# A change to a kernel

A Trainium2 kernel in raw Bass. Each change is traced through the code before it is run; then its result is given, and at the end why.

## The inputs

From the reference program:

~~~python
kernel_name = 'mk_gnn_resnorm_d2_gnn_r32_9b8321'
~~~

The reference program's inputs, by name, type and shape:

~~~text
x: float32 [3125, 128]
src: int32 [103125]
dst: int32 [103125]
edge_type_8: int32 [103125]
edge_weight: float32 [103125]
L0_gnn_conv_w: float32 [3, 128, 128]
L0_gnn_conv_b: float32 [3, 128]
L0_gnn_lin_w: float32 [128, 512]
L0_gnn_lin_b: float32 [128]
L1_gnn_bases: float32 [4, 128, 128]
L1_gnn_w_comp: float32 [8, 4]
~~~

## The kernel

This version passes the check below. Parts that the changes do not touch are left out, as marked.

~~~python
import concourse.bass as bass
from concourse import mybir
from contextlib import ExitStack
def build_program(nc, x, src, dst, etype, eweight, conv_w, conv_b, lin_w, lin_b, bases, w_comp, out):
    fp32, bf16 = mybir.dt.float32, mybir.dt.bfloat16
    i32, u32 = mybir.dt.int32, mybir.dt.uint32
    ALU = mybir.AluOpType
    ACT = mybir.ActivationFunctionType
    AX = mybir.AxisListType
    ds = bass.ds
    P = 128
    N, D = x.shape
    E = src.shape[0]
    LAYERS = conv_w.shape[0]
    RELS, NB = w_comp.shape
    BLK = 125
    NBLK = N // BLK
    ROWL = E // BLK
    TILES = -(-E // P)
    TPB = 33
    BT = 3
    TB = TPB // BT
    GB = [0, 12, 24, TPB]
    DN = 64
    DH = 16
    SN = N - DN * DH
    NCHK = -(-SN // P)
    LNODES = SN - P * (NCHK - 1)
# ... lines 29 to 36 stand in the diff
    assert NCHK == DH + 1 and DN == 8 * QD and PAIRS == P * PG
    PADN = 4095
    assert N == NBLK * BLK and E == ROWL * BLK and 0 < LNODES <= P
    BW = 5
# ... lines 41 to 46 left out
    NSMP = E // SSTEP // BLK
    GRP = 4
    GN = GRP * BW
    NGRP = -(-(N // BW) // GRP)
    CH = 480
    GPC = CH // GN
    NCH = -(-N // CH)
    LASTG = NGRP - GPC * (NCH - 1)
    CW = [CH] * (NCH - 1) + [N - CH * (NCH - 1)]
    SW = [CH] * (NCH - 1) + [LASTG * GN]
    COFF = [CH * NBLK * c for c in range(NCH)]
# ... lines 58 to 60 left out
    WN = 48
    WBACK = 21
    LO = [P * j // TPB - WBACK for j in range(TPB)]
    MAGIC = 12582912.0
# ... lines 65 to 69 left out
    with ctx:
        def sb(name, shape, dt):
            return ctx.enter_context(nc.sbuf_tensor(name, shape, dt))
        def sem(name):
            return ctx.enter_context(nc.semaphore(name))
        ps = ctx.enter_context(nc.psum_tensor("ps", [P, 8, 512], fp32))
        arena = sb("arena", [P, ADJ], bf16)
# ... lines 77 to 96 left out
        def carve(byte, cols, dt, size):
            return arena[:, byte // 2:(byte + cols * size) // 2].bitcast(dt)
        dstP = carve(0, ROWL, i32, 4)
# ... lines 100 to 102 left out
        swin = carve(13056, UB * SSTEP, i32, 4).rearrange("p (b e) -> p b e", b=UB)
        swinf = carve(16384, UB * SSTEP, fp32, 4).rearrange("p (b e) -> p b e", b=UB)
        EW = UB * WIN
        dwin = carve(20480, EW, i32, 4).rearrange("p (b e) -> p b e", b=UB)
        ewin = carve(25600, EW, i32, 4).rearrange("p (b e) -> p b e", b=UB)
# ... lines 108 to 112 left out
        raws = [carve(72000 + 3584 * a, RAW, dt, 4).rearrange("p (b e) -> p b e", b=7)
                for a, dt in enumerate((i32, i32, i32, fp32))]
        rawf = [carve(86400 + 3584 * a, RAW, fp32, 4).rearrange("p (b e) -> p b e", b=7) for a in range(3)] + [raws[3]]
        edgeT = [carve(97280 + 3328 * a, TILES, dt, 4) for a, dt in enumerate((fp32, u32, fp32, fp32))]
# ... lines 117 to 124 left out
        uflat = arena[:, 50304 // 2:(50304 + 7168 + 16384) // 2]
        sT = [uflat[:, 1280 * a:1280 * (a + 1)] for a in range(2)]
        identb = arena[:, 47616 // 2:47616 // 2 + P]
        totals = carve(47872, 4, fp32, 4)
# ... lines 129 to 136 stand in the diff
        hot = [[uflat[:, 3584 + OHC * (2 * s + a):3584 + OHC * (2 * s + a + 1)].rearrange("p (j v t) -> p j v t", v=P, t=2)
                for a in range(2)] for s in range(SLOTS // 2)]
        iota_v = uflat[:, 2560:2560 + 2 * P].rearrange("p (v t) -> p v t", t=2)
        over = uflat[:, 2560 + 2 * P:2560 + 2 * P + 2 * NGRP].bitcast(fp32)
        above = [arena[:, 74000 // 2 + 500 * s:74000 // 2 + 500 * (s + 1)] for s in range(SLOTS)]
        RB = CH * NBLK * 2
        h_old = [carve(RB * l, N, fp32, 4) for l in range(LAYERS)]
        basesS = carve(12544, NB * D, fp32, 4).rearrange("p (b d) -> p b d", b=NB)
        srcI = carve(14592, TS, u32, 4)
# ... lines 146 to 160 stand in the diff
        carry = carve(118592, NB * P, fp32, 4)
        aggf = carve(120640, NB * P, fp32, 4).rearrange("p (b n) -> p b n", b=NB)
        aggD = carve(122688, NB * DN, fp32, 4).rearrange("p (b n) -> p b n", b=NB)
        bnst = carve(123712, UBT * 8, fp32, 4).rearrange("p (t s) -> p t s", t=UBT)
# ... lines 165 to 169 left out
        idxg = carve(124448, TPB, u32, 4)
        iota_w = carve(124608, CODES, fp32, 4)
# ... lines 172 to 177 left out
        x1rD = dinv_all[:, 0:DH * D].rearrange("p (s d) -> p s d", s=DH)
        hotD = dinv_all[:, DH * D:DH * D + 8 * BLK].rearrange("p (s i v) -> p s i v", s=2, i=4)
        MS = 4
        mov = hT[:, 0:MS * BT * NB * WN].rearrange("p (s i b w) -> p s i b w", s=MS, i=BT, b=NB)
        movD = u[:, :, :, :].rearrange("p s k d -> p (s k d)")[:, 0:2 * 8 * NB * CODES].bitcast(fp32).rearrange("p (s i b w) -> p s i b w", s=2, i=4, b=NB)
        H4 = 12544
        g_h = [carve(H4 * l, N, fp32, 4) for l in range(LAYERS)]
        g_hs = carve(H4 * 3, N, fp32, 4)
        g_iota = carve(H4 * 4, N, fp32, 4)
        g_hot = carve(H4 * 5, N, fp32, 4)
        G0 = H4 * 6
        g_dst, g_src, g_w, g_ty = [carve(G0 + 3328 * a, TILES, dt, 4) for a, dt in enumerate((fp32, u32, fp32, fp32))]
# ... lines 190 to 233 left out
        s_tot = sem("totals_ready")
# ... lines 235 to 237 left out
        s_adj = sem("adjacency_written")
# ... lines 239 to 244 left out
        s_agg = sem("aggregated")
# ... lines 246 to 261 left out
        s_stl = sem("window_starts_loaded")
        s_wpos = sem("window_starts_known")
        s_wraw = sem("node_windows_loaded")
        s_wflt = sem("node_windows_as_floats")
        s_nid = sem("node_numbers_made")
        s_wjob = sem("node_windows_transposed")
        s_wev = sem("node_windows_copied")
        s_rel = sem("coefficients_of_layer_done")
# ... lines 270 to 295 left out
        s_vch = sem("dve_chain")
# ... lines 297 to 332 left out
        GC = UBT * BLK
        GW = [min(N, GC * (c + 1)) - GC * c for c in range(NUB)]
# ... lines 335 to 352 left out
        def general_pool(pool):
# ... lines 354 to 358 left out
            for p in range(1, PASSES):
# ... lines 360 to 364 left out
                with pool.Fori(0, TILES) as t:
# ... lines 366 to 368 left out
                    nc.gpsimd.indirect_dma_start(out=g_rows[:, :], out_offset=None, in_=table,
                                                 in_offset=bass.IndirectOffsetOnAxis(ap=g_idx1[:, 0:1], axis=0)).then_inc(e_ga[p - 1], 16)
        def general_act(act):
            act.wait_ge(e_mm, TILES + 1)
            for c in range(NUB):
                ins = nc.scalar.activation(dinv_all[:, GC * c:GC * c + GW[c]], ps[:, c, 0:GW[c]], ACT.Sqrt, bias=onesf[:, 0:1])
# ... lines 375 to 382 left out
        def general_dve(dve, link):
# ... lines 384 to 394 left out
            def onehots(p):
                with dve.Fori(0, TILES) as t:
# ... lines 397 to 399 left out
                    if p <= LAYERS:
                        V.tensor_scalar(g_hot[:, :], g_iota[:, :], g_dst[:, ds(t, 1)], None, ALU.is_equal).then_inc(e_hot, 1)
                    else:
                        co = g_coef[:, ds(t, 1), p - 1 - LAYERS]
                        V.tensor_scalar(g_hot[:, :], g_iota[:, :], g_dst[:, ds(t, 1)], co, ALU.is_equal, ALU.mult).then_inc(e_hot, 1)
# ... lines 405 to 409 left out
            for l in range(LAYERS):
                link(V.tensor_copy(g_h[l][:, :], hT[:, :]))
                V.tensor_tensor(g_hs[:, :], hT[:, :], dinv_all[:, :], ALU.mult).then_inc(e_hs, 1)
# ... lines 413 to 419 left out
                for c in range(NUB):
                    w, at = GW[c], GC * c
# ... lines 422 to 424 left out
                    V.tensor_scalar(m, z, bias, 0.0, ALU.add, ALU.min).then_inc(e_min, 1)
# ... lines 426 to 428 left out
                    V.scalar_tensor_tensor(h, m, -1.0, h, ALU.add, ALU.add).then_inc(e_h, 1)
                    dve.wait_ge(e_h, NUB * l + c + 1)
            link(V.tensor_tensor(g_xb[0:BLK], g_xb[0:BLK], g_linb[0:BLK, None, :].broadcast_to([BLK, NBLK, D]), ALU.add))
            def take(n, j, into):
# ... lines 433 to 435 left out
                V.tensor_tensor(o, ps[0:BLK, 7, 0:nb * D].rearrange("p (s d) -> p s d", d=D), o, ALU.add).then_inc(e_lc, 1)
            def norm(r, v):
                for s in range(NBLK):
                    link(V.bn_stats(g_bn[0:BLK, 0:6], v[0:BLK, s, :]))
                    ins = V.bn_aggr(g_mv[0:BLK, s, :], g_bn[0:BLK, 0:6])
                    ins.then_inc(e_var, 1) if s == NBLK - 1 else link(ins)
                dve.wait_ge(e_std, r + 1)
                link(V.reciprocal(g_std[0:BLK, 0:NBLK], g_std[0:BLK, 0:NBLK]))
                for s in range(NBLK):
                    ins = V.tensor_scalar(v[0:BLK, s, :], v[0:BLK, s, :], g_mv[0:BLK, s, 0:1], g_std[0:BLK, s:s + 1], ALU.subtract, ALU.mult)
                    ins.then_inc((e_x1, e_y)[r], 1) if s == NBLK - 1 else link(ins)
# ... lines 447 to 453 left out
            for b in range(NB):
                onehots(1 + LAYERS + b)
                for c in range(NUB):
                    ins = V.tensor_copy(g_hs[:, GC * c:GC * c + GW[c]], ps[:, c, 0:GW[c]])
                    ins.then_inc(e_agg, 1)
# ... lines 459 to 462 left out
        def general_pe(pe):
# ... lines 464 to 507 left out
            for b in range(NB):
# ... lines 509 to 513 left out
                for j in range(NUB):
                    pe.wait_ge(e_lc, NUB * (1 + b) + j)
                    for q, s in enumerate(blocks_of(j)):
# ... lines 517 to 519 left out
        def _(sp):
            sp.dma_start(dstP[0:BLK, :], dst.rearrange("(p t) -> p t", t=ROWL)).then_inc(s_dst, 16)
            for a, arr in enumerate((dst, src, etype, eweight)):
                sp.dma_start(raws[a][:, 0:6, :], arr[0:BIG * P].rearrange("(b p e) -> p b e", p=P, e=P)).then_inc(s_raw[a], 16)
            sp.wait_ge(s_pad, 4)
            for a, arr in enumerate((dst, src, etype, eweight)):
                sp.dma_start(raws[a][0:TAILR - 1, 6, :], arr[BIG * P:E - LEFT].rearrange("(p e) -> p e", e=P)).then_inc(s_raw[a], 16)
                sp.dma_start(raws[a][TAILR - 1:TAILR, 6, 0:LEFT], arr[E - LEFT:E].rearrange("(p e) -> p e", e=LEFT)).then_inc(s_raw[a], 16)
            sp.dma_start(wst, conv_w.rearrange("l o i -> o l i")).then_inc(s_wl, 16)
            sp.dma_start(lst, lin_w).then_inc(s_wl, 16)
            with nc.allow_non_contiguous_dma(reason="three short columns"):
                sp.dma_start(convb[:, :], conv_b.rearrange("l d -> d l")).then_inc(s_wl, 16)
            sp.dma_start(compB[:, :], w_comp.rearrange("(o r) b -> o (r b)", o=1).broadcast_to([P, RELS * NB])).then_inc(s_wl, 16)
# ... lines 533 to 538 left out
            for a, t in enumerate((dlT, edgeT[1], edgeT[2], edgeT[3], edgeT[0])):
                sp.dma_start(edge_d[a], t[:, :]).then_inc(s_edst, 16)
            sp.wait_ge(s_dinvd, 16)
            with nc.allow_non_contiguous_dma(reason="a column per row block"):
# ... lines 543 to 553 stand in the diff
            sp.dma_start(h_old[0], hT[:, :]).then_inc(s_hs, 16)
            A0 = NCH * (LAYERS - 1)
            sp.wait_ge(s_edst, 80)
            sp.dma_start(srcI[:, :], edge_d[1][:, 0:TS]).then_inc(s_back[0], 16)
            sp.dma_start(dl[:, :], edge_d[0][:, 0:TS]).then_inc(s_back[0], 16)
            sp.dma_start(basesS[:, :, :], bases.rearrange("b i o -> i b o")).then_inc(s_back[0], 16)
            sp.dma_start(wE[:, 0:DC], edge_d[3][:, 0:DC]).then_inc(s_back[1], 16)
            sp.dma_start(tyE[:, 0:DC], edge_d[2][:, 0:DC]).then_inc(s_back[1], 16)
# ... lines 562 to 568 stand in the diff
            for j in range(NUB):
                b0, b1 = blocks_of(j)[0], blocks_of(j)[-1] + 1
                sp.wait_ge(s_x1, j + 1)
                sp.dma_start(x1_d[b0 * BLK:b1 * BLK, :].rearrange("(s p) d -> p s d", p=BLK), xb[0:BLK, b0:b1, :]).then_inc(s_x1d, 16)
# ... lines 573 to 576 left out
            with sp.If(covered == 1):
                sp.wait_ge(s_x1d, 16 * NUB)
                sp.dma_start(x1r[:, 0:NCHK - 1, :], x1_d[0:FULL, :].rearrange("(s p) d -> p s d", p=P)).then_inc(s_x1r, 16)
                sp.dma_start(x1r[0:LNODES, NCHK - 1, :], x1_d[FULL:SN, :]).then_inc(s_x1r, 16)
                sp.dma_start(x1rD[0:DN], x1_d[SN:N, :].rearrange("(s p) d -> p s d", p=DN)).then_inc(s_x1r, 16)
                sp.wait_ge(s_y, 1)
                sp.dma_start(out[0:P, :], ystage[:, 0, :]).then_inc(s_out, 16)
                out_w = out[SN:N, :].rearrange("(s p) d -> s p d", p=DN)
                with sp.Fori(1, NCHK - 1) as c:
                    sp.wait_ge(s_dy, c)
                    sp.dma_start(out_w[ds(c - 1, 1), :, :].rearrange("s p d -> (s p) d"), ystageD[0:DN, 0, :]).then_inc(s_dout, 16)
                    sp.wait_ge(s_y, c + 1)
                    sp.dma_start(out_v[ds(c, 1), :, :].rearrange("s p d -> (s p) d"), ystage[:, 0, :]).then_inc(s_out, 16)
                sp.wait_ge(s_dy, DH)
                sp.dma_start(out[N - DN:N, :], ystageD[0:DN, 0, :]).then_inc(s_dout, 16)
                sp.wait_ge(s_y, NCHK)
                sp.dma_start(out[FULL:SN, :], ystage[0:LNODES, 0, :]).then_inc(s_out, 16)
                sp.wait_ge(s_out, 16 * NCHK)
                sp.wait_ge(s_dout, 16 * DH)
# ... lines 596 to 598 left out
        def _(pool):
            for a in range(4):
                nc.gpsimd.memset(raws[a][:, 6, :], PADN if a == 0 else 0).then_inc(s_pad, 1)
            nc.gpsimd.iota(thr[:, :], pattern=[[BW, NBUK]], base=0, channel_multiplier=0, allow_small_or_imprecise_dtypes=True).then_inc(s_iota, 1)
            nc.gpsimd.iota(thr_g[:, :], pattern=[[BW * P, UB]], base=0, channel_multiplier=BW, allow_small_or_imprecise_dtypes=True).then_inc(s_iota, 1)
            nc.gpsimd.iota(iota_f[:, :], pattern=[[1, P]], base=0, channel_multiplier=-1, allow_small_or_imprecise_dtypes=True).then_inc(s_iota, 1)
            nc.gpsimd.iota(iota_v[:, :, :], pattern=[[1, P], [0, 2]], base=0, channel_multiplier=0, allow_small_or_imprecise_dtypes=True).then_inc(s_iota, 1)
            nc.gpsimd.iota(baseT[:, :], pattern=[[P, TILES]], base=0, channel_multiplier=0, allow_small_or_imprecise_dtypes=True).then_inc(s_iota, 1)
# ... lines 607 to 614 left out
            for b in range(UB):
                nc.gpsimd.indirect_dma_start(out=swin[:, b, :], out_offset=None, in_=edges_of[0],
                                             in_offset=bass.IndirectOffsetOnAxis(ap=idx_s[:, b:b + 1], axis=0)).then_inc(s_swin, 16)
            pool.wait_ge(s_idxw, 1)
            for b in range(UB):
                for a, win in enumerate((dwin, ewin)):
                    nc.gpsimd.indirect_dma_start(out=win[:, b, 0:WUSE], out_offset=None, in_=edges_of[a],
                                                 in_offset=bass.IndirectOffsetOnAxis(ap=idx_w[:, b:b + 1], axis=0)).then_inc(s_bwin, 16)
            for t in range(NUB + 1):
                if t < NUB:
# ... lines 625 to 627 left out
                    nc.gpsimd.tensor_tensor(wk, wk, u[0:BLK, b0:b0 + nb, 0, :], ALU.subtract).then_inc(s_r1, 1)
                if t >= 1:
                    b0, nb = blocks_of(t - 1)[0], len(blocks_of(t - 1))
                    pool.wait_ge(s_mid, t)
                    wk = work[0:BLK, (t - 1) % 3, 0:nb * D].rearrange("p (s d) -> p s d", d=D)
# ... lines 633 to 648 stand in the diff
            nc.gpsimd.iota(iota_w[:, :], pattern=[[1, CODES]], base=0, channel_multiplier=0, allow_small_or_imprecise_dtypes=True).then_inc(s_zero, 1)
            nc.gpsimd.memset(carry[:, :], 0.0).then_inc(s_zero, 1)
            pool.wait_ge(s_agg, NCH * (LAYERS - 1) + 6)
            nc.gpsimd.iota(iota_l[:, :], pattern=[[1, BLK]], base=0, channel_multiplier=0, allow_small_or_imprecise_dtypes=True).then_inc(s_zero, 1)
# ... lines 653 to 655 left out
            with pool.If(covered == 1):
                def gathers(c, first, count=TPB):
                    for g in range(sum(1 for a in GB if a < count)):
# ... lines 659 to 662 left out
                        nc.gpsimd.tensor_tensor(fst[:, 12:13], epst[:, 0:1], epst[:, 0:1], ALU.add).then_inc(s_pch, 1)
                        for j in range(GB[g], min(count, GB[g + 1])):
                            nc.gpsimd.indirect_dma_start(out=gat[:, j, :], out_offset=None, in_=x1_d,
                                                         in_offset=bass.IndirectOffsetOnAxis(ap=idxg[:, j:j + 1], axis=0)).then_inc(s_g[j // BT], 16)
# ... lines 667 to 673 left out
        def _(act):
            for a in range(3):
                act.wait_ge(s_raw[a], 48)
                nc.scalar.copy(rawf[a][:, 0:6, :], raws[a][:, 0:6, :]).then_inc(s_rawf, 1)
                nc.scalar.copy(rawf[a][0:TAILR, 6, :], raws[a][0:TAILR, 6, :]).then_inc(s_rawf, 1)
            n = 0
            def take(dest, rows, cols):
                nonlocal n
                act.wait_ge(s_job, n + 1)
                nc.scalar.copy(dest, ps[0:rows, n % 7, 0:cols]).then_inc(s_ev, 1)
# ... lines 684 to 694 left out
            for a in range(2):
                for q in range(3):
# ... lines 697 to 699 left out
                    for bb in range(nb):
                        ins = nc.scalar.copy(o[:, bb, :, :], ps[:, n % 7, 256 * bb:256 * bb + 256].rearrange("p (h g) -> p h g", h=2))
                        if bb == nb - 1:
                            ins.then_inc(s_ev, 1)
                        else:
                            ins.then_inc(s_ach, 1)
                    n += 1
            act.wait_ge(s_edst, 80)
            act.wait_ge(s_tot, 2)
            act.wait_ge(s_const, 6)
            act.wait_ge(s_ev, NJ)
            def write_block(c, i, slot):
# ... lines 712 to 714 left out
                at = i * (2 * GN) + slot * GN
                nc.scalar.copy(region[:, :, at:at + GN], ps[:, 3 + k % SLOTS, 0:GN * NBLK].rearrange("p (n s) -> p s n", s=NBLK), saturate=False).then_inc(s_ach, 1)
                counts = ps[:, 3 + k % SLOTS, 0:GN * NBLK]
                nc.scalar.activation(above[k % SLOTS], counts, ACT.Relu, bias=minus7[:, 0:1], accum_out=over[:, k:k + 1]).then_inc(s_adj, 1)
            def parts(l, t):
                if t < NUB:
                    b0, nb = blocks_of(t)[0], len(blocks_of(t))
                    act.wait_ge(s_uf, NUB * l + t + 1)
                    nc.scalar.copy(u[0:BLK, b0:b0 + nb, 0, :], work[0:BLK, t % 3, 0:nb * D].rearrange("p (s d) -> p s d", d=D)).then_inc(s_hi, 1)
                if 0 < t <= NUB:
                    b0, nb = blocks_of(t - 1)[0], len(blocks_of(t - 1))
                    act.wait_ge(s_r1, NUB * l + t)
                    nc.scalar.copy(u[0:BLK, b0:b0 + nb, 1, :], work[0:BLK, (t - 1) % 3, 0:nb * D].rearrange("p (s d) -> p s d", d=D)).then_inc(s_mid, 1)
            def exps(l, c):
                act.wait_ge(s_rd, 2 * NCH * l + 2 * c + 2)
# ... lines 730 to 735 left out
            for c in range(1, NCH):
# ... lines 737 to 740 left out
                for i in range(1, (GPC if c < NCH - 1 else LASTG) // 2):
                    for slot in range(2):
                        write_block(c, i, slot)
            write_block(NCH - 1, LASTG // 2, 0)
            for c in (NCH - 2, NCH - 1):
                exps(0, c)
# ... lines 747 to 753 stand in the diff
                for c in range(NCH):
                    exps(l, c)
            for j in range(NUB + 1):
# ... lines 757 to 760 left out
                if j > 0:
                    b0, nb = blocks_of(j - 1)[0], len(blocks_of(j - 1))
                    act.wait_ge(s_shift, j)
                    for q in range(b0, b0 + nb):
                        ins = nc.scalar.activation(xb[0:BLK, q, :], xb[0:BLK, q, :], ACT.Identity, bias=shift[0:BLK, q:q + 1], scale=rstd[0:BLK, q:q + 1])
                        ins.then_inc(s_x1, 1) if q == b0 + nb - 1 else ins.then_inc(s_ach, 1)
            act.wait_ge(s_flag, 1)
            covered = act.value_load(flag[0:1, 0:1], min_val=0, max_val=1)
            with act.If(covered == 1):
                act.wait_ge(s_zero, 4)
                nc.scalar.copy(ps[:, 4, 0:CODES], iota_w[:, :]).then_inc(s_iw, 1)
                def onehots(c, k):
                    for i in range(4):
                        ins = nc.scalar.activation(hotD[:, k % 2, i, :], iota_l[:, :], ACT.Abs, bias=nloD[:, ds(c * (4 * QD) + (4 * k + i), 1)])
                        if i == 3:
                            ins.then_inc(s_abs, 1)
                        else:
                            ins.then_inc(s_ach, 1)
                    act.wait_ge(s_abs, c * QD + (k + 1))
                    hq = hotD[:, k % 2, :, :].rearrange("p i v -> p (i v)")
                    nc.scalar.activation(hq, hq, ACT.Relu, bias=onesf[:, 0:1], scale=-1.0).then_inc(s_ho, 1)
# ... lines 782 to 790 stand in the diff
                            ins.then_inc(s_ach, 1)
                def root(c):
                    act.wait_ge(s_fv, c + 1)
                    nc.scalar.activation(fst[:, 8:9], fst[:, 7:8], ACT.Sqrt, bias=epst[:, 0:1]).then_inc(s_fs, 1)
                def root_dense(h):
                    act.wait_ge(s_dv, h + 1)
                    nc.scalar.activation(fstD[0:DN, 8:9], fstD[0:DN, 7:8], ACT.Sqrt, bias=epst[0:DN, 0:1]).then_inc(s_dsq, 1)
                def copy_dense(h):
                    act.wait_ge(s_dp, h + 1)
                    nc.scalar.copy(aggD[:, :, :].rearrange("p b n -> p (b n)"), ps[:, 5, 0:NB * DN]).then_inc(s_da, 1)
                def chunk(c, rank, half, following=True):
                    for k in range(QD):
                        if k == 0 and rank >= 2:
                            act.wait_ge(s_dp, c - 1)
                        evict(c, k, half)
                        if k < QD - 2:
                            onehots(c, k + 2)
                        elif following:
# ... lines 809 to 819 left out
                with act.Fori(1, DH // 2 - 1) as i:
# ... lines 821 to 832 left out
        def _(dve):
            chain = [0]
            def link(ins):
                chain[0] = chain[0] + 1
                ins.then_inc(s_vch, 1)
                dve.wait_ge(s_vch, chain[0])
# ... lines 839 to 871 left out
            V.scalar_tensor_tensor(baseT[:, 0:TS], dlT[:, 0:TS], float(WN), inT[:, 0:TS], ALU.is_lt, ALU.mult,
                                   accum_out=totals[:, 1:2]).then_inc(s_dl, 1)
# ... lines 874 to 880 left out
            V.scalar_tensor_tensor(swf[:, :, :], hif[:, :, :], float(-BLK), swf[:, :, :], ALU.mult, ALU.add).then_inc(s_win, 1)
# ... lines 882 to 884 left out
            V.scalar_tensor_tensor(hif[:, :, :], dwf[:, :, :], float(NBLK), hif[:, :, :], ALU.mult, ALU.add).then_inc(s_win, 1)
# ... lines 886 to 889 left out
            V.tensor_reduce(totals[:, 0:1], deg[:, :, :], AX.XY, ALU.add).then_inc(s_tot, 1)
            dve.wait_ge(s_tot, 1)
# ... lines 892 to 894 left out
            for k in range(1, BW):
                ins = V.tensor_tensor(nstart[:, :, k], nstart[:, :, k - 1], degc[:, :, k - 1], ALU.add)
                if k < BW - 1:
                    link(ins)
                else:
                    ins.then_inc(s_st, 1)
# ... lines 901 to 904 left out
            V.tensor_copy(flagf[:, 0:1], totals[:, 0:1]).then_inc(s_tot, 1)
            BANK0 = [0, 1, 2, 7, 0, 1, 2]
            def onehots(k, pair, first, groups=2):
                if not first:
                    dve.wait_ge(s_blk, k - (SLOTS - 2))
                for a in range(2):
                    w = (P, QW)[a]
                    codes = sT[a][:, ds(k * 8, 8 * groups)].rearrange("p (j t) -> p j t", t=2)
                    V.tensor_tensor(hot[pair][a][:, 0:GRP * groups, 0:w, :], iota_v[:, None, 0:w, :].broadcast_to([P, GRP * groups, w, 2]),
                                    codes[:, :, None, :].broadcast_to([P, GRP * groups, w, 2]), ALU.is_equal).then_inc(s_hot, 1)
            def scaled(l, t):
# ... lines 916 to 921 left out
                V.tensor_tensor(wk, ps[0:BLK, bank, 0:nb * D].rearrange("p (s d) -> p s d", d=D),
                                dinv_col[0:BLK, b0:b0 + nb, None].broadcast_to([BLK, nb, D]), ALU.mult).then_inc(s_uf, 1)
            def parts(l):
                for t in range(NUB + 2):
                    if t < NUB:
                        scaled(l, t)
                    if 1 <= t <= NUB:
# ... lines 929 to 932 left out
                        V.tensor_tensor(wk, wk, u[0:BLK, b0:b0 + nb, 0, :], ALU.subtract).then_inc(s_r1, 1)
                    if t >= 2:
# ... lines 935 to 938 left out
                        V.tensor_tensor(u[0:BLK, b0:b0 + nb, 2, :], wk, u[0:BLK, b0:b0 + nb, 1, :], ALU.subtract).then_inc(s_u, 1)
                dve.wait_ge(s_u, NUB * l + NUB)
            def post(l, c):
                w, at = CW[c], CH * c
                z, m = work[:, 0, 0:w], work[:, 1, 0:w]
                h = hT[:, at:at + w]
                b = convb[:, ds(l, 1)]
                dve.wait_ge(s_agg, NCH * l + c + 1)
                V.tensor_tensor(z, ps[:, agg_bank(l, c), 0:w], dinv_all[:, at:at + w], ALU.mult).then_inc(s_rd, 1)
                dve.wait_ge(s_rd, 2 * NCH * l + 2 * c + 1)
                V.tensor_scalar(m, z, b, 0.0, ALU.add, ALU.min).then_inc(s_rd, 1)
                dve.wait_ge(s_rd, 2 * NCH * l + 2 * c + 2)
                link(V.tensor_scalar(z, z, b, 0.0, ALU.add, ALU.max))
                link(V.tensor_tensor(h, h, z, ALU.add))
# ... lines 953 to 986 stand in the diff
                if i == 1:
                    dve.wait_ge(s_dinvl, 16)
                if 1 <= i <= NUB:
                    scaled(0, i - 1)
            dve.wait_ge(s_u, NUB)
            for c in range(1, NCH):
                for pair in range(2):
                    onehots(GPC * c + 2 * pair, pair, False)
                if c == 2:
                    dve.wait_ge(s_hs, 32)
# ... lines 997 to 1005 stand in the diff
                        onehots(i * SLOTS + (GPC * c + 2 * pair), pair, False)
            onehots(NGRP - 1, 0, False, groups=1)
            for c in (NCH - 2, NCH - 1):
                post(0, c)
            parts(1)
            dve.wait_ge(s_adj, NGRP)
            link(V.tensor_reduce(excess[:, :], over[:, :], AX.X, ALU.max))
            dve.wait_ge(s_hs, 48)
# ... lines 1014 to 1037 stand in the diff
            for t in range(NUB + 1):
                if t < NUB:
                    b0, nb = blocks_of(t)[0], len(blocks_of(t))
                    dve.wait_ge(s_lin, t + 1)
                    y = xb[0:BLK, b0:b0 + nb, :]
                    link(V.tensor_tensor(y, ps[0:BLK, 5 + t % 3, 0:nb * D].rearrange("p (s d) -> p s d", d=D), y, ALU.add))
                    for q in range(nb):
                        link(V.bn_stats(bnst[0:BLK, q, 0:6], xb[0:BLK, b0 + q, :]))
                    for q in range(nb):
                        ins = V.bn_aggr(mv[0:BLK, b0 + q, :], bnst[0:BLK, q, 0:6])
                        ins.then_inc(s_var, 1) if q == nb - 1 else link(ins)
                    dve.wait_ge(s_var, t + 1)
                if t > 0:
# ... lines 1051 to 1053 left out
                    V.scalar_tensor_tensor(shift[0:BLK, b0:b0 + nb], mv[0:BLK, b0:b0 + nb, 0], -1.0, rstd[0:BLK, b0:b0 + nb],
                                           ALU.mult, ALU.mult).then_inc(s_shift, 1)
# ... lines 1056 to 1060 left out
            with dve.If(covered == 1):
# ... lines 1062 to 1068 left out
                def moving(c, q, head, n=BT):
# ... lines 1070 to 1073 left out
                    for i in range(n):
                        ins = V.scalar_tensor_tensor(mov[:, q % MS, i, :, :], ps[:, 4:5, 0:WN].broadcast_to([P, NB, WN]),
# ... lines 1076 to 1078 left out
                        if i == n - 1:
                            ins.then_inc(s_m, 1)
                def quad(c, k, head):
                    if not head or k >= 2:
                        dve.wait_ge(s_sb, c * QD + (k - 1))
                    for i in range(4):
                        ins = V.scalar_tensor_tensor(movD[:, k % 2, i, :, :], ps[:, 4:5, 0:CODES].broadcast_to([P, NB, CODES]),
# ... lines 1086 to 1088 left out
                        if i == 3:
                            ins.then_inc(s_md, 1)
# ... lines 1091 to 1102 left out
                def stats_dense(h):
# ... lines 1104 to 1108 left out
                    V.bn_aggr(fstD[0:DN, 6:8], fstD[0:DN, 0:6]).then_inc(s_dv, 1)
                def norm_dense(h, first):
# ... lines 1111 to 1114 left out
                    V.tensor_scalar(ystageD[0:DN, 0, :], ystageD[0:DN, 1, :], fstD[0:DN, 6:7], fstD[0:DN, 9:10], ALU.subtract, ALU.mult).then_inc(s_dy, 1)
                    dve.wait_ge(s_dy, h + 1)
                def norm(c, first):
# ... lines 1118 to 1121 left out
                    V.tensor_scalar(ystage[:, 0, :], ystage[:, 1, :], fst[:, 6:7], fst[:, 9:10], ALU.subtract, ALU.mult).then_inc(s_y, 1)
                    dve.wait_ge(s_y, c + 1)
                def chunk(c, rank, count=TPB, following=TPB):
                    at_stats, at_norm = (7, 9) if count == TPB else (6, 6)
                    for q in range(-(-count // BT)):
# ... lines 1127 to 1138 left out
                        if q == 3 and rank >= 1:
                            dve.wait_ge(s_mu, c * TB + 2)
                            V.tensor_tensor(aggf[:, :, :].rearrange("p b n -> p (b n)"), ps[:, 2, 0:NB * P], acc[:, :], ALU.add).then_inc(s_af, 1)
# ... lines 1142 to 1167 left out
        def _(pe):
# ... lines 1169 to 1204 left out
            pe.wait_ge(s_tot, 2)
# ... lines 1206 to 1234 left out
            def own_loops(l, c):
                lo, end = CH * c, CH * c + CW[c]
                while lo < end:
# ... lines 1238 to 1242 left out
                    lo = hi
# ... lines 1244 to 1251 left out
            for c in range(1, NCH):
                pairs = (GPC if c < NCH - 1 else LASTG) // 2
                per = -(-(NBLK - 1) // pairs)
# ... lines 1255 to 1261 left out
                for q in range(per):
                    rows(0, c - 1, q, first=(q == 0))
                for i in range(1, pairs):
                    for half, k in enumerate((GPC * c + 2 * i, GPC * c + 2 * i + 1)):
                        build(k, k % SLOTS, False, c - 1, i * per + half * (per // 2), 3 * (per // 2))
                if c == NCH - 1:
                    build(NGRP - 1, 0, False)
                own_loops(0, c - 1)
                rows(0, c - 1, NBLK - 1, end=True).then_inc(s_agg, 1)
            pe.wait_ge(s_adj, NGRP)
            pe.wait_ge(s_rd, 2 * (NCH - 1 - 3) + 1)
            for s in range(NBLK - 1):
                rows(0, NCH - 1, s, first=(s == 0))
            own_loops(0, NCH - 1)
            rows(0, NCH - 1, NBLK - 1, end=True).then_inc(s_agg, 1)
            for l in range(1, LAYERS):
                if l > 1:
                    pe.wait_ge(s_rel, l - 1)
                for j in range(NUB):
                    pe.wait_ge(s_h, l * NCH + (cover(j) - NCH))
# ... lines 1282 to 1299 stand in the diff
                    for s in range(NBLK - 1):
                        if c == 0 and s % UBT == 0:
                            pe.wait_ge(s_u, NUB * l + s // UBT + 1)
# ... lines 1303 to 1306 left out
                    rows(l, c, NBLK - 1, end=True).then_inc(s_agg, 1)
            pe.wait_ge(s_flag, 1)
            pe.wait_ge(s_rel, LAYERS - 1)
            pe.wait_ge(s_hs, 16 * LAYERS + 16)
            pe.wait_ge(s_back[0], 48)
            for j in range(NUB):
                pe.wait_ge(s_h, NCH * (LAYERS - 1) + cover(j))
                if j >= 3:
                    pe.wait_ge(s_var, j - 2)
                for q, s in enumerate(blocks_of(j)):
# ... lines 1317 to 1323 left out
            with pe.If(covered == 1):
# ... lines 1325 to 1340 left out
                def quad(c, k, head):
# ... lines 1342 to 1345 left out
                    for i in range(4):
                        at = NB * CODES * (i % 2)
# ... lines 1348 to 1350 left out
                def dense(s, half):
# ... lines 1352 to 1417 left out
~~~

## The check

Each version is built for the chip and then run in the instruction-level simulator with its race detector on. The run must end, and the outputs must be finite and agree with the reference within bounds. A version can fail by a data race, a semaphore race, a deadlock, NaN or inf, wrong values, a read of memory that it has not written, or a refusal by the build. The simulator fills memory that was never written with NaN and refuses most reads of bytes that still belong to an earlier tile.

## Change 1, to the kernel above

~~~diff
--- before.py
+++ after.py
@@ -29,8 +29,8 @@
     LTILES = -(-(LNODES * TPB) // P) + 6
     TS = TPB * (NCHK - 1) + LTILES
     PAIRS = DH * DN // 2
-    EC = 3 * (-(-(TS + PAIRS) // 3))
-    DC = EC - PAIRS
+    DC = TS + TS % 2
+    EC = DC + PAIRS
     QD = 8
     CODES = 2 * NBLK
     PG = PAIRS // P
@@ -129,8 +129,8 @@
         flagf = carve(47904, 4, fp32, 4)
         degc = sb("degc", [P, UB, BW], fp32)
         nstart = sb("nstart", [P, UB, BW], fp32)
-        wposf = sb("wposf", [P, 2 * PG], fp32)
-        wpos = sb("wpos", [P, 2 * PG], u32)
+        wposf = sb("wposf", [P, PG], fp32)
+        wpos = sb("wpos", [P, PG], u32)
         excess = sb("excess", [P, 1], fp32)
         minus7 = sb("minus7", [P, 1], fp32)
         OHC = 2 * P * GRP * 2
@@ -146,15 +146,16 @@
         dl = carve(16800, TS, fp32, 4)
         hiD = carve(19008, PAIRS, fp32, 4)
         nloD = carve(21056, PAIRS, fp32, 4)
-        rawD = [carve(RB + PAIRS * 4 * a, PAIRS, dt, 4).rearrange("p (g e) -> p g e", g=PG) for a, dt in enumerate((i32, i32, i32, fp32))]
-        rawDf = [carve(RB + PAIRS * 4 * a, PAIRS, fp32, 4).rearrange("p (g e) -> p g e", g=PG) for a in range(4)]
+        rawD = [carve(2 * RB + PAIRS * 4 * a, PAIRS, dt, 4).rearrange("p (g e) -> p g e", g=PG) for a, dt in enumerate((i32, i32, i32, fp32))]
+        rawDf = [carve(2 * RB + PAIRS * 4 * a, PAIRS, fp32, 4).rearrange("p (g e) -> p g e", g=PG) for a in range(4)]
         tyE = carve(RB + 12544, EC, fp32, 4)
         wE = carve(RB + 16800, EC, fp32, 4)
         linbB = carve(RB + 21056, D, fp32, 4)
         nodeD = carve(RB + 21568, PAIRS, fp32, 4)
-        dstD = carve(2 * RB + 12544, PAIRS, fp32, 4)
+        dstD = hiD
+        insD = carve(78592, PAIRS, fp32, 4)
+        srcHi = carve(80640, PAIRS, fp32, 4)
         coef = carve(2 * RB + 12544, NB * EC, fp32, 4).rearrange("p (b t) -> p b t", b=NB)
-        relw = ps[:, 5:8, 0:EC // 3]
         sD = [carve(at, DN * NB * NBLK, fp32, 4).rearrange("p (m n) -> p m n", n=DN) for at in (23104, 78144)]
         xb = carve(103744, NBLK * D, fp32, 4).rearrange("p (s d) -> p s d", s=NBLK)
         acc = carve(116544, NB * P, fp32, 4)
@@ -543,11 +544,10 @@
                 sp.dma_start(dinv_col[0:BLK, :], dinv_d[0:N].rearrange("(s p) -> p s", p=BLK)).then_inc(s_dinvl, 16)
             sp.dma_start(dinv_all[:, :], dinv_d[0:N].rearrange("(o n) -> o n", o=1).broadcast_to([P, N])).then_inc(s_dinva, 16)
             sp.wait_ge(s_std_d, 16)
-            starts = start_d[SN:N].rearrange("(g h w p) -> h w p g", g=PG, h=4, w=2)
-            with nc.allow_non_contiguous_dma(reason="a word per node"):
+            starts = start_d[SN:N].rearrange("(g h p w) -> w h p g", g=PG, h=4, w=2)
+            with nc.allow_non_contiguous_dma(reason="a word per pair of nodes"):
                 for h in range(4):
-                    for w in range(2):
-                        sp.dma_start(wposf[32 * h:32 * h + 32, PG * w:PG * w + PG], starts[h, w]).then_inc(s_stl, 16)
+                    sp.dma_start(wposf[32 * h:32 * h + 32, :], starts[0, h]).then_inc(s_stl, 16)
             sp.wait_ge(s_ev, NJ)
             sp.wait_ge(s_tot, 2)
             sp.dma_start(h_d[0], hT[:, :]).then_inc(s_hs, 16)
@@ -562,7 +562,8 @@
             sp.dma_start(linbB[:, :], lin_b.rearrange("(o d) -> o d", o=1).broadcast_to([P, D])).then_inc(s_back[1], 16)
             for l in range(1, LAYERS):
                 sp.wait_ge(s_h, NCH * l)
-                sp.wait_ge(s_wjob, 4)
+                if l == LAYERS - 1:
+                    sp.wait_ge(s_wjob, 4)
                 sp.dma_start(h_old[l], hT[:, :]).then_inc(s_hs, 16)
             sp.wait_ge(s_agg, A0 + 4)
             sp.dma_start(xb[0:BLK], x.rearrange("(s p) d -> p s d", p=BLK)).then_inc(s_back[4], 16)
@@ -633,16 +634,16 @@
                     nc.gpsimd.tensor_tensor(u[0:BLK, b0:b0 + nb, 2, :], wk, u[0:BLK, b0:b0 + nb, 1, :], ALU.subtract).then_inc(s_u, 1)
             pool.wait_ge(s_ev, NJ)
             pool.wait_ge(s_tot, 2)
-            nc.gpsimd.iota(nodeD[:, :].rearrange("p (h q) -> p h q", h=DH), pattern=[[DN, DH], [1, DN // 2]],
+            nc.gpsimd.iota(nodeD[:, :].rearrange("p (h q) -> p h q", h=DH), pattern=[[DN, DH], [2, DN // 2]],
                            base=SN, channel_multiplier=0, allow_small_or_imprecise_dtypes=True).then_inc(s_nid, 1)
             pool.wait_ge(s_wpos, 1)
+            pool.wait_ge(s_agg, NCH + 1)
             flat = [a.rearrange("(n o) -> n o", o=1) for a in (dst, src, etype, eweight)]
             for a in range(4):
                 for g in range(PG):
-                    for w in range(2):
-                        nc.gpsimd.indirect_dma_start(out=rawD[a][:, g, DN * w:DN * w + DN], out_offset=None, in_=flat[a],
-                                                     in_offset=bass.IndirectOffsetOnAxis(ap=wpos[:, PG * w + g:PG * w + g + 1], axis=0)).then_inc(s_wraw, 16)
-            pool.wait_ge(s_wraw, 16 * 8 * PG)
+                    nc.gpsimd.indirect_dma_start(out=rawD[a][:, g, :], out_offset=None, in_=flat[a],
+                                                 in_offset=bass.IndirectOffsetOnAxis(ap=wpos[:, g:g + 1], axis=0)).then_inc(s_wraw, 16)
+            pool.wait_ge(s_wraw, 16 * 4 * PG)
             for a in range(3):
                 nc.gpsimd.tensor_copy(rawDf[a][:, :, :], rawD[a][:, :, :]).then_inc(s_wflt, 1)
             pool.wait_ge(s_agg, NCH * (LAYERS - 1) + 5)
@@ -747,7 +748,7 @@
             for l in range(1, LAYERS):
                 for t in range(NUB + 1):
                     parts(l, t)
-                if l == 1:
+                if l == LAYERS - 1:
                     for a, o in enumerate((dstD, nloD, tyE[:, DC:EC], wE[:, DC:EC])):
                         act.wait_ge(s_wjob, a + 1)
                         nc.scalar.copy(o, ps[:, 1 + a, 0:PAIRS]).then_inc(s_wev, 1)
@@ -782,9 +783,9 @@
                 def evict(c, k, half):
                     act.wait_ge(s_sb, c * QD + (k + 1))
                     for w in range(2):
-                        at = 4 * k + 2 * w
-                        o = sD[half][0:BLK].rearrange("p m (t n) -> p m t n", t=2)[:, :, :, at:at + 2]
-                        ins = nc.scalar.copy(o, ps[0:BLK, 6 + w, 0:2 * NB * CODES].rearrange("p (n m t) -> p m t n", n=2, t=2))
+                        at = 8 * k + 4 * w
+                        o = sD[half][0:BLK, :, at:at + 4].rearrange("p m (n t) -> p m n t", t=2)
+                        ins = nc.scalar.copy(o, ps[0:BLK, 6 + w, 0:2 * NB * CODES].rearrange("p (n m t) -> p m n t", n=2, t=2))
                         if w == 1:
                             ins.then_inc(s_se, 1)
                         else:
@@ -953,34 +954,35 @@
                 dve.wait_ge(s_exp, NCH * l + c + 1)
                 V.scalar_tensor_tensor(h, m, -1.0, h, ALU.add, ALU.add).then_inc(s_h, 1)
                 dve.wait_ge(s_h, NCH * l + c + 1)
-            def thirds(v):
-                return v.rearrange("p (k n) -> p k n", k=3)
-            def relation(r):
-                link(V.scalar_tensor_tensor(relw, thirds(tyE[:, :]), float(r), thirds(wE[:, :]), ALU.is_equal, ALU.mult))
+            def relation(r, dense):
+                lo, n, k = (DC, PAIRS, 1) if dense else (0, DC, 2)
+                part = lambda v: v.rearrange("p (k n) -> p k n", k=k)
+                relw = ps[:, 5:5 + k, 0:n // k]
+                link(V.scalar_tensor_tensor(relw, part(tyE[:, lo:lo + n]), float(r), part(wE[:, lo:lo + n]), ALU.is_equal, ALU.mult))
                 for b in range(NB):
                     s = compB[:, r * NB + b:r * NB + b + 1]
-                    cb = thirds(coef[:, b, :])
+                    cb = part(coef[:, b, lo:lo + n])
                     if r == 0:
                         ins = V.tensor_scalar(cb, relw, s, None, ALU.mult)
                     else:
                         ins = V.scalar_tensor_tensor(cb, relw, s, cb, ALU.mult, ALU.add)
-                    if r % (RELS // 2) == RELS // 2 - 1 and b == NB - 1:
+                    if r == RELS - 1 and b == NB - 1:
                         ins.then_inc(s_rel, 1)
-                        dve.wait_ge(s_rel, r // (RELS // 2) + 1)
+                        dve.wait_ge(s_rel, 2 if dense else 1)
                     else:
                         link(ins)
             def windows():
                 dve.wait_ge(s_wev, 4)
                 dve.wait_ge(s_nid, 1)
-                link(V.tensor_scalar(nodeD[DN:P, :], nodeD[DN:P, :], float(DN // 2), None, ALU.add))
-                link(V.scalar_tensor_tensor(dstD[:, :], dstD[:, :], 0.0, nodeD[:, :], ALU.add, ALU.is_equal, accum_out=totals[:, 3:4]))
-                link(V.tensor_tensor(wE[:, DC:EC], wE[:, DC:EC], dstD[:, :], ALU.mult))
-                link(V.tensor_scalar(hiD[:, :], nloD[:, :], 0.5, 1.0 / BLK, ALU.add, ALU.mult))
-                link(V.tensor_scalar(hiD[:, :], hiD[:, :], -0.5, MAGIC, ALU.add, ALU.add))
-                link(V.tensor_scalar(hiD[:, :], hiD[:, :], MAGIC, None, ALU.subtract))
-                link(V.scalar_tensor_tensor(nloD[:, :], hiD[:, :], float(BLK), nloD[:, :], ALU.mult, ALU.subtract))
-                link(V.tensor_scalar(hiD[0:DN, :], hiD[0:DN, :], 2.0, None, ALU.mult))
-                link(V.tensor_scalar(hiD[DN:P, :], hiD[DN:P, :], 2.0, 1.0, ALU.mult, ALU.add))
+                link(V.tensor_tensor(dstD[:, :], dstD[:, :], nodeD[:, :], ALU.subtract))
+                link(V.tensor_scalar(insD[:, :], dstD[:, :], 0.0, None, ALU.is_ge))
+                link(V.scalar_tensor_tensor(insD[:, :], dstD[:, :], 2.0, insD[:, :], ALU.is_lt, ALU.mult, accum_out=totals[:, 3:4]))
+                link(V.tensor_tensor(wE[:, DC:EC], wE[:, DC:EC], insD[:, :], ALU.mult))
+                link(V.tensor_scalar(srcHi[:, :], nloD[:, :], 0.5, 1.0 / BLK, ALU.add, ALU.mult))
+                link(V.tensor_scalar(srcHi[:, :], srcHi[:, :], -0.5, MAGIC, ALU.add, ALU.add))
+                link(V.tensor_scalar(srcHi[:, :], srcHi[:, :], MAGIC, None, ALU.subtract))
+                link(V.scalar_tensor_tensor(nloD[:, :], srcHi[:, :], float(BLK), nloD[:, :], ALU.mult, ALU.subtract))
+                link(V.scalar_tensor_tensor(hiD[:, :], srcHi[:, :], 2.0, dstD[:, :], ALU.mult, ALU.add))
                 link(V.tensor_tensor(totals[:, 1:2], totals[:, 1:2], totals[:, 3:4], ALU.add))
             for i in range(GPC // 2):
                 onehots(2 * i, i % 2, i < 2)
@@ -997,9 +999,9 @@
                     dve.wait_ge(s_dinva, 16)
                 if c >= 2:
                     post(0, c - 2)
-                if c == 3:
-                    dve.wait_ge(s_stl, 128)
-                    link(V.tensor_scalar(wposf[:, :], wposf[:, :], 0.0, float(E - DN), ALU.max, ALU.min))
+                if c == 4:
+                    dve.wait_ge(s_stl, 64)
+                    link(V.tensor_scalar(wposf[:, :], wposf[:, :], 0.0, float(E - P), ALU.max, ALU.min))
                     V.tensor_copy(wpos[:, :], wposf[:, :]).then_inc(s_wpos, 1)
                 with dve.Fori(1, (GPC if c < NCH - 1 else LASTG) // SLOTS) as i:
                     for pair in range(2):
@@ -1014,24 +1016,26 @@
             dve.wait_ge(s_back[1], 48)
             for c in range(NCH):
                 post(1, c)
-                if c == 0:
-                    windows()
-                    V.tensor_scalar(totals[:, 2:3], excess[:, :], 0.0, float(E) / P, ALU.is_equal, ALU.mult).then_inc(s_tot, 1)
-                elif c <= RELS // 2:
-                    relation(c - 1)
+                if 1 <= c <= RELS // 2:
+                    relation(2 * c - 2, False)
+                    relation(2 * c - 1, False)
             L = LAYERS - 1
             parts(L)
             dve.wait_ge(s_hs, 16 * LAYERS + 16)
             for c in range(NCH):
                 post(L, c)
-                if c == 1:
+                if c == 0:
+                    windows()
+                    V.tensor_scalar(totals[:, 2:3], excess[:, :], 0.0, float(E) / P, ALU.is_equal, ALU.mult).then_inc(s_tot, 1)
+                if c == 3:
                     dve.wait_ge(s_totp, 1)
                     link(V.tensor_scalar(flagf[0:1, 0:3], ps[0:1, 7, 0:3], float(E), None, ALU.is_equal))
                     link(V.tensor_tensor(flagf[0:1, 0:1], flagf[0:1, 0:1], flagf[0:1, 1:2], ALU.mult))
                     link(V.tensor_tensor(flagf[0:1, 0:1], flagf[0:1, 0:1], flagf[0:1, 2:3], ALU.mult))
                     V.tensor_copy(flag[0:1, 0:1], flagf[0:1, 0:1]).then_inc(s_flag, 1)
                 if 1 <= c <= RELS // 2:
-                    relation(RELS // 2 + c - 1)
+                    relation(2 * c - 2, True)
+                    relation(2 * c - 1, True)
                 if c == RELS // 2 + 1:
                     dve.wait_ge(s_back[4], 16)
                     link(V.tensor_tensor(xb[0:BLK], xb[0:BLK], linbB[0:BLK, None, :].broadcast_to([BLK, NBLK, D]), ALU.add))
@@ -1282,18 +1286,18 @@
                     if j >= 3:
                         pe.wait_ge(s_uf, NUB * l + j - 2)
                     products(l, j)
-                if l == 1:
+                if l == LAYERS - 1:
                     pe.wait_ge(s_wflt, 3)
                     for a in range(4):
                         for g in range(PG):
                             last = T.transpose(ps[:, 1 + a, P * g:P * (g + 1)], rawDf[a][:, g, :], ident[:, :])
                         last.then_inc(s_wjob, 1)
                 for c in range(NCH):
-                    if l == 1 and c == 1:
+                    if l == LAYERS - 1 and c == 1:
                         pe.wait_ge(s_wev, 4)
                     if c >= 5:
                         pe.wait_ge(s_rd, 2 * NCH * l + 2 * (c - 5) + 1)
-                    if l == LAYERS - 1 and c == 1:
+                    if l == LAYERS - 1 and c == 3:
                         pe.wait_ge(s_tot, 3)
                         pe.wait_ge(s_dl, 1)
                         T.matmul(ps[0:1, 7, 0:3], onesf[:, 0:1], totals[:, 0:3], start=True, stop=True).then_inc(s_totp, 1)
~~~

### Trace

1. The diff by hunk.
- Sizes: `DC = TS + TS % 2`, `EC = DC + PAIRS`.
- `wposf`, `wpos` shrink from 2*PG to PG columns.
- `rawD`/`rawDf` move from RB to 2*RB. `dstD` becomes `hiD`; `insD` sits at 78592 and `srcHi` at 80640; `relw` is now local.
- SP: four loads into `wposf`, and the `s_wjob` wait only at the last layer.
- Pool: `nodeD` pattern steps by 2; new wait `s_agg >= NCH + 1`; one gather per (a, g), with `s_wraw` to 16*4*PG.
- ACT: window copies at the last layer; `evict` layout.
- DVE: `relation(r, dense)`, `windows()` moved, the clamp moved to c == 4, the flag to c == 3.
- PE: transposes in the last layer, totals matmul at c == 3.

2. Numbers. BLK is 125, and `NCHK == DH + 1` = 17 forces 2048 < SN <= 2176, so N = 3125, NBLK = 25, SN = 2101, LNODES = 53. NCH = 7 and RB = 480*25*2 = 24000. LTILES = 14 + 6 = 20, TS = 528 + 20 = 548, PAIRS = 512, PG = 4. So DC = 548 and EC = 1060. `tyE` takes 4240 bytes, 36544 to 40784, below `wE` at 40800; `wE` ends at 45040, below `linbB` at 45056. These fit. NGRP = ceil(625/4) = 157.

3. Are the pair windows consistent? `(g h p w) -> w h p g` gives row 32h+p, column g the start of node SN + 256g + 64h + 2p, which is pair 128g + 32h + p. The transpose into columns P*g puts pair q at column q. `nodeD` is SN + 64h + 2j for column 32h + j, that is SN + 2q. They agree. The DMA total is 4 loads of 16, so `s_stl, 64` is right; gathers are 16 of 16, matching 16*4*PG. The clamp to E - P keeps a 128-word window inside the arrays.

4. Does the encoding match `evict`? `hiD = 2*srcHi + (dst - node)`, with weights zeroed by `insD` unless the offset is 0 or 1. Code 2*hi + t therefore splits as (m t), and the copy places pair n and node t at 8k + 4w + 2n + t. The last trip, k = 7, w = 1, ends at 64 = DN. The layout holds. Aliasing `dstD` to `hiD` is safe in order: `insD` reads `dstD` before the last line overwrites it elementwise, each step linked.

5. Relations. Layer 1 runs r = 0..RELS-1 on [0, DC) as 2 by 274 columns in banks 5 and 6, and the last r raises `s_rel` to 1. The last layer runs the dense 512 columns in bank 5 and raises it to 2. PE's `s_rel, l - 1` before the products of layer 2 and `s_rel, LAYERS - 1` at the end correspond (`h_old` and the `s_hs` counts imply LAYERS = 3). An odd RELS would lose a relation, but the old halves assumed an even one too.

6. Could the moved work deadlock? In layer 2, PE transposes wait on `s_wflt, 3`; Pool raises it after `s_wpos` (DVE, layer 0, c = 4) and `s_agg` 8, both earlier. ACT copies wait on `s_wjob`, PE at c == 1 on `s_wev, 4`. `windows()` runs after `post(L, 0)`, and PE waits `s_tot, 3` only at c == 3. SP's `h_old[2]` waits `s_wjob, 4`, and DVE's `s_hs, 64` comes before `post(L, 0)`. No cycle appears.

7. New `insD`/`srcHi` bytes, 78592 to 82688. Their only writer here is `windows()` after `post(L, 0)`, which waited `s_agg` for chunk 0 of the last layer. If the adjacency of chunk 0 lies there, PE has finished with it. The defining lines of the region are left out; the order is at least the plausible one.

8. New `rawD` bytes: 48000 + 2048a, so 48000 to 56192, with `rawD[3]` at 54144 to 56192. What else lies there?
- `h_old[2]`, 48000 to 60500: written after `s_wjob, 4`, so after the transposes have read. Closed.
- `sT` (50304 to 55424), `iota_v` (55424 to 55936), `hot`: last used in layer 0 one-hot building, which precedes `s_adj` = NGRP, and PE waits that before finishing layer 0. Closed.
- `over = uflat[:, 2560 + 2 * P:2560 + 2 * P + 2 * NGRP]`: starts at 50304 + 2*2816 = 55936 and ends at 56564. It overlaps `rawD[3]` in 55936 to 56192, columns 0 to 63 of `over`.

9. Who reads `over`, and when? DVE runs `parts(1)`, then `dve.wait_ge(s_adj, NGRP)`, then `link(V.tensor_reduce(excess[:, :], over[:, :], AX.X, ALU.max))`. That reduce increments only `s_vch`, on which DVE waits. Next come `s_hs, 48`, `s_back[1], 48` and `post(1, 0)`, whose first wait is `s_agg` >= 8.

10. Who writes it now? Pool's gather of `eweight` into `rawD[3]`, after `pool.wait_ge(s_wpos, 1)` and `pool.wait_ge(s_agg, NCH + 1)`, that is 8. The eighth increment is PE's last `rows(1, 0, NBLK - 1, end=True)`. Does this increment follow the reduce? PE's DVE-side waits on the way there are `s_h` up to 7 (from `post(0, 6)`), `s_uf`, and `s_u` (from `parts(1)`). All of those are raised before the reduce in DVE's program. After the reduce, DVE raises nothing others wait on until `post(1, 0)`, and that itself waits for `s_agg` 8. So PE can reach 8 with the reduce not yet completed.

11. Does another route order them? The new wait orders the gather after the ACT writes of `over` (PE waits `s_adj, NGRP`). The old `s_wflt` wait in layer 1 is gone, and it would not involve the reduce. Lines 1303 to 1306 of PE are left out, but a wait there could order the reduce only through `s_vch`, since DVE has no other increment between the reduce and `post(1, 0)`. Engines are independent processors synchronised by semaphores, the Trainium skill's overview states, so likely timing (25 `rows` calls against one short reduce) is not an order.

12. Weighing. The arithmetic, waits and layouts hold elsewhere. The read of `over` by DVE and the DMA write of `rawD[3]` share 256 bytes per partition with no semaphore between them. In time the reduce probably comes first, so values would likely be right, but a race detector judging by ordering would report it at the layer-1 gathers. The forecast is a data race; the remaining doubt is whether the detector notices an overlap that the schedule happens to keep apart.

Verdict before the run: it fails with a data race (chance of passing: 27 in 100).

### Result

The version failed with a data race.

~~~text
RaceCondition: Single-core race (core 0)
WRITE(arena) without proper synchronization with prior op READ(arena) which is DVE instruction #301, but this WRITE is only synchronized with DVE instructions through #300. The current op is SDMA packets on SWDGE queue 0 (qPoolDynamic) engines 0,1,2,3,4,5,6,7,8,9,10,11,12,13,14,15 (#30 on engine 0).
Prior Instruction I-3169 : DVE TensorReduce wait:S[adjacency_written]>=157 out=[dt.float32@excess_set:[[1, 128], [1, 1]]] in=[dt.float32@arena_set+13984:[[39250, 128], [1, 157]]] op=AluOpType.max axis=AxisListType.X  update:S[dve_chain]++1
Current Instruction I-337 :  PL DMACopy out=[dt.float32@arena_set+13920:[[39250, 128], [1, 128]]] in=[dt.float32@in_edge_weight_dram_set:[[1, 103125], [1, 1]], dt.uint32@wpos_set+3:[[4, 128], [1, 1]], R[Pool_last_index_335]] queue=qPoolDynamic mode=Copy oob_is_err=True cce_op=AluOpType.bypass single_packet=False ant_dge_precooked=False  update:S[node_windows_loaded]+=16
~~~

## Trying a fix

Steps 8 to 10 found it: DVE #301 is the `excess` reduce over `over` from byte 13984*4 = 55936; the `rawD[3]` gather with `wpos_set+3` writes 55680 to 56192. `s_agg` 8 orders DVE only through #300, so Pool needs a later DVE increment.

~~~diff
--- before.py
+++ after.py
@@ -639,4 +639,5 @@
             pool.wait_ge(s_wpos, 1)
             pool.wait_ge(s_agg, NCH + 1)
+            pool.wait_ge(s_rd, 2 * NCH + 1)
             flat = [a.rearrange("(n o) -> n o", o=1) for a in (dst, src, etype, eweight)]
             for a in range(4):
~~~

The seven `post(0, c)` raise `s_rd` to 14; the 15th increment comes from `post(1, 0)`, after the linked reduce. Later increments follow DVE's own wait for 15, so the count is safe. No cycle appears: `post(1, 0)` needs nothing from these gathers, whose `s_wflt` PE awaits only in the last layer. The remaining risk is a second fault in moved PSUM or arena work, behind left-out lines. Chance of passing: 79 in 100.

The patched version passed the check.

The run confirms that `s_rd` at 2 * NCH + 1 = 15 orders the gathers after the reduce, without a deadlock; the patched version was not run on a chip. The patch cures the fault but holds all sixteen gathers, though only the `g` = 3 gather of `rawD[3]` meets `over`; the wait could stand before that one. The kept `s_agg` wait is now implied, since `post(1, 0)` waits for 8 first. No run tested the change's other hunks alone.

## Why change 1 failed

The rule is the message's: a write must be synchronized with another engine's prior read of the same bytes. Before the change no wait was needed for this pair, since `rawD` lay at 24000 to 32192, clear of `over`.

The overview page of the Trainium skill calls unsynced concurrent access a real hazard. Harm on a chip is unclear, since neither version was run on one; a spoiled `excess` would feed the flag that selects the path.

The trace in hindsight. The forecast was right. Steps 8 to 10 decided it, and the message settles step 12's doubt whether the detector reports the pair.

Step 8 is false in listing "`hot`" among what lies in 48000 to 56192: `hot` starts at 50304 + 7168 = 57472. Its list also leaves out `sD[0]`, which runs from 23104 to 48704 and which `evict` writes only after ACT's wait on `s_flag`, and the tensors `g_hs` and `g_iota` of the general path.

Step 7 rested on left-out lines ("If the adjacency of chunk 0 lies there"); step 11 partly on lines 1303 to 1306. Step 7's "only writer" also leaves out `sD[1]`, which starts at 78144 and covers these bytes; `evict` writes it only after ACT's wait on `s_flag`, which DVE raises after `windows()`, so the order holds. It leaves out `raws[1]` and `raws[2]` as well, which cover the same bytes from 75584 to 82752 and are loaded at the start of the kernel, and `g_src` and `g_w` of the general path. The pass of the patched version supports step 7's bytes, which it keeps.

To carry over. When a staging buffer moves to another part of a shared arena, list each tensor in the new byte range with its reads and writes, and check that each of them is ordered before the new writer, for example by a semaphore raised by that access or by a later instruction that waits for it, or else after the moved buffer's last read; here the last reader raised only a semaphore that its own engine waits on.
